# A change to a kernel

A Trainium2 kernel in raw Bass. Each change is traced through the code before it is run; then its result is given, and at the end why.

## The inputs

The reference program's inputs, by name, type and shape:

~~~text
x: float32 [8, 256, 128]
ctx_1024: float32 [8, 256, 128]
L0_attn_W_qkv: float32 [384, 128]
L0_attn_b_qkv: float32 [384]
L0_attn_W_out: float32 [128, 128]
L0_attn_b_out: float32 [128]
L0_xattn_Wq: float32 [128, 128]
L0_xattn_bq: float32 [128]
L0_xattn_Wk: float32 [128, 128]
L0_xattn_bk: float32 [128]
L0_xattn_Wv: float32 [128, 128]
L0_xattn_bv: float32 [128]
L0_ffn_scores: float32 [512, 8]
L0_ffn_expert_weights: float32 [512, 2]
L0_ffn_top_experts: int32 [512, 2]
L0_ffn_w1: float32 [128, 1024]
L0_ffn_w2: float32 [1024, 128]
L1_attn_W_qkv: float32 [384, 128]
L1_attn_b_qkv: float32 [384]
L1_xattn_Wq: float32 [128, 128]
L1_xattn_bq: float32 [128]
L1_xattn_Wk: float32 [128, 128]
L1_xattn_bk: float32 [128]
L1_xattn_Wv: float32 [128, 128]
L1_xattn_bv: float32 [128]
L1_xattn_Wo: float32 [128, 128]
L1_xattn_bo: float32 [128]
L1_ffn_routing_token: float32 [128]
L1_ffn_gamma_l: float32 [128]
L1_ffn_w1_l: float32 [64, 128]
L1_ffn_b1_l: float32 [64]
L1_ffn_w2_l: float32 [128, 64]
L1_ffn_b2_l: float32 [128]
L1_ffn_gamma_h: float32 [128]
L1_ffn_w1_h: float32 [512, 128]
L1_ffn_b1_h: float32 [512]
L1_ffn_w2_h: float32 [128, 512]
L1_ffn_b2_h: float32 [128]
~~~

## The kernel

This version passes the check below. Parts that the changes do not touch are left out, as marked.

~~~python
import concourse.bass as bass
from concourse import mybir
from contextlib import ExitStack
import numpy as np
fp32 = mybir.dt.float32
bf16 = mybir.dt.bfloat16
int32 = mybir.dt.int32
ALU = mybir.AluOpType
ACT = mybir.ActivationFunctionType
AX = mybir.AxisListType
B, S, D = 8, 256, 128
P = 128
NT = S // P
H, DH = 16, 8
G = 4
NG = H // G
EPS = 1e-5
L = 4
FT = 4
NF = 8
NC = 5
KEFF = 144.0
TOPK = 128
NEVER = -3e38
X = 0
BLOCKS = (25, 24)
LEVEL0 = 62.0
SHIFT_AT = (2, 4)
# ... lines 29 to 38 stand in the diff
        def sb(name, shape, dt=fp32):
            return ctx.enter_context(nc.sbuf_tensor(name + "_sb", shape, dt))
        def ps(name, shape, dt=fp32):
            return ctx.enter_context(nc.psum_tensor(name, shape, dt))
        def sem(name):
            return ctx.enter_context(nc.semaphore(name))
        x_all = sb("x_all", [P, B * NT, D])
        ctxT = sb("ctxT", [P, B * S])
        ident = sb("ident", [P, P])
        ident_bf = sb("ident_bf", [P, P], bf16)
        minus_half = sb("minus_half", [P, FT])
        fill = sb("fill", [97, S], bf16)
        w_att = sb("w_att", [P, L, 4, D])
        b_qk = sb("b_qk", [P, L, 2])
        b_vo = sb("b_vo", [P, L, 2, D])
        stats = sb("stats", [P, 2, NT, 6])
        mv = sb("mv", [P, 2, NT, 2])
        rstd = sb("rstd", [P, 2, NT])
        xn = sb("xn", [P, 2, NT, D])
        xnT = sb("xnT", [P, 2, S])
        qkf = sb("qkf", [P, 2, 2, S])
        rest = sb("rest", [P, 2, S])
        parts = sb("parts", [P, 2, 2, 3, S], bf16)
        stack = sb("stack", [P, 3, 2, H, S], bf16)
        v_aug = sb("v_aug", [P, 4, NT, H, 32])
        negmax = sb("negmax", [P, 2, NT, H], bf16)
# ... lines 65 to 67 left out
        den_inv = sb("den_inv", [P, NT, H])
# ... lines 69 to 98 left out
        xr = sb("xr", [P, 2, NT, D])
        xrT = sb("xrT", [P, B * S])
        d_w1 = sb("d_w1", [P, NC, P])
        d_b1 = sb("d_b1", [P, NC])
        d_w2 = sb("d_w2", [P, NC, D])
# ... lines 104 to 106 left out
        d_hT = stack_free[:, 0:8 * NC * P].rearrange("p (u f q) -> p u f q", u=2, f=NC)
        heavy = stack_free[:, 8 * NC * P:8 * NC * P + B * S].rearrange("p (t d) -> p t d", d=D)
        rows_free = iter(range(8 * NC * P + B * S, 3 * H * S, S))
# ... lines 110 to 132 left out
        s1_ps = [ps(f"s1_ps{i}", [P, NT, S]) for i in range(2)]
        s2_ps = [ps(f"s2_ps{i}", [P, NT, S]) for i in range(2)]
        pv_ps = [ps(f"pv_ps{i}", [P, 2, S]) for i in range(2)]
        prep_ps = ps("prep_ps", [P, 2, S])
        out_ps = ps("out_ps", [P, 512])
        prep_bf = prep_ps[:, :, :].bitcast(bf16)
        scratch = [nc.dram_tensor(f"scratch{i}", [2, 3, DH, H, S], bf16).ap() for i in range(2)]
# ... lines 140 to 150 left out
        part1_ready, rest_ready, parts_ready = sem("part1_ready"), sem("rest_ready"), sem("parts_ready")
# ... lines 152 to 154 left out
        s1_psum, max_ready, maxT_psum, maxT_ready = sem("s1_psum"), sem("max_ready"), sem("maxT_psum"), sem("maxT_ready")
        max_in = [[sem(f"max_in{i}{hf}") for hf in range(2)] for i in range(3)]
        s2_psum, exp_ready, pv_psum, uT_ready = sem("s2_psum"), sem("exp_ready"), sem("pv_psum"), sem("uT_ready")
# ... lines 158 to 169 left out
        d_in, d_folded, s_tok_ready, z_stats_ready, z_mv_ready, z_ready, rn_step, rn_ready = (
            sem("d_in"), sem("d_folded"), sem("s_tok_ready"), sem("z_stats_ready"), sem("z_mv_ready"), sem("z_ready"), sem("rn_step"), sem("rn_ready"))
        xr_ready, xrT_psum, xrT_ready, light_bias = sem("xr_ready"), sem("xrT_psum"), sem("xrT_ready"), sem("light_bias")
        d_h_psum, d_h_ready, d_y_psum, light_done, heavy_copied, heavy_ready = (
            sem("d_h_psum"), sem("d_h_ready"), sem("d_y_psum"), sem("light_done"), sem("heavy_copied"), sem("heavy_ready"))
# ... lines 175 to 188 left out
                return item(i + 3)
            return None
        def v_count(n):
            return n + 1 if n < B else max(B, n + 1 - B)
        def in_middle(n):
            return B + AHEAD <= n < 3 * B + AHEAD_C
        def ahead(i, d):
            return [n for n in (i + d, i + d + 1) if n - i == d + (n >= 3 * B) and in_middle(n)]
        FFN_STEP = B + 5
        def steps_of(lo):
            return range(-3, B) if lo == 0 else range(B - 1, 2 * B + 2)
        def item(m):
            return m if m < B else m + 2 * B
        def batch(n):
            return n % B if n < 2 * B else (n + FT // NT) % B
        def tiles(n):
            return slice(NT * batch(n), NT * batch(n) + NT)
        def last_tiles(b):
            return tiles(3 * B + b)
# ... lines 208 to 217 stand in the diff
                tiles = slice(4 * c, 4 * c + 4)
                sp.dma_start(x_all[:, tiles, :], t["x"].rearrange("b (t p) d -> p (b t) d", p=P)[:, tiles, :]).then_inc(x_in[c], 16)
            load_x(0)
            sp.dma_start(w_att[:, 0:1, :, :], t["w_att"][0:1].rearrange("l w p d -> p l w d")).then_inc(w_in, 16)
            sp.dma_start(b_qk[:, :, :], t["b_qk"]).then_inc(w_in, 16)
            sp.dma_start(b_vo[:, :, :, :].rearrange("p l w d -> p (l w d)"), t["b_vo"].rearrange("l w d -> (l w d)").partition_broadcast(P)).then_inc(w_in, 16)
            def fill_stack(s3):
                sp.dma_start(stack[6 * DH:96, s3].rearrange("p a h n -> p (a h) n"),
                             fill[6 * DH:96, :].unsqueeze(1).broadcast_to([96 - 6 * DH, 2 * H, S])).then_inc(filled[s3], 16)
                sp.dma_start(stack[96:97, s3, 1], fill[96:97, :].unsqueeze(1).broadcast_to([1, H, S])).then_inc(filled[s3], 16)
            sp.wait_ge(fill_ready, 2)
            fill_stack(0)
            load_x(1)
            sp.dma_start(w_att[:, 1:2, :, :], t["w_att"][1:2].rearrange("l w p d -> p l w d")).then_inc(w_cross_in, 16)
            def load_ctx(part):
                half = slice(part * B * S // 2, (part + 1) * B * S // 2)
                sp.dma_start(ctxT[:, half], t["ctxT"][:, half]).then_inc(ctx_in[part], 16)
            load_ctx(0)
            def load_for_later(i):
# ... lines 237 to 248 left out
                if i == 5:
                    for dst, name in ((d_w1[:, :, :], "d_w1"), (d_b1[:, :], "d_b1"), (gamma[:, :], "gamma")):
                        sp.dma_start(dst, t[name]).then_inc(d_in, 16)
                if i == 6:
                    sp.dma_start(d_w2[:, :, :], t["d_w2"]).then_inc(d_in, 16)
                    sp.dma_start(d_b2[:, :, :].rearrange("p l d -> p (l d)"), t["d_b2"].rearrange("l d -> (l d)").partition_broadcast(P)).then_inc(d_in, 16)
                    sp.dma_start(route[:, :], t["route"].partition_broadcast(P)).then_inc(d_in, 16)
            def bounce(n):
                u, s3 = n % 2, n % 3
                sp.wait_ge(parts_ready, n + 1)
                if n >= 2:
                    sp.wait_ge(stacked[(n - 2) % 3], 96 * ((n - 2) // 3 + 1))
                sp.dma_start(scratch[u].rearrange("a j d h n -> (d h) (a j) n"),
                             parts[:, u].rearrange("p a j n -> p (a j) n")).then_inc(scratch_in[u], 16)
            def load_stack(n):
                u, s3 = n % 2, n % 3
                sp.wait_ge(scratch_in[u], 16 * (n // 2 + 1))
                if n >= 3:
                    sp.wait_ge(s2_psum, H * (n - 2))
                for r, m, j in ((0, 3, 0), (3, 2, 1), (5, 1, 2)):
                    sp.dma_start(stack[DH * r:DH * (r + m), s3, 1], scratch[u][1, 0:m].rearrange("j d h n -> (j d) h n")
                                 ).then_inc(stacked[s3], 16)
                    sp.dma_start(stack[DH * r:DH * (r + m), s3, 0].rearrange("p h n -> p (h n)"),
                                 scratch[u][0, j:j + 1].rearrange("j d h n -> j d (h n)").broadcast_to([m, DH, H * S])
# ... lines 273 to 297 left out
        def _(pool):
# ... lines 299 to 301 left out
            pool.affine_select(out=ident[:, :], in_=ident[:, :], compare_op=ALU.not_equal, fill=1.0, base=0,
                               pattern=[[-1, P]], channel_multiplier=1).then_inc(pool_const, 1)
            pool.wait_ge(pool_const, 3)
            pool.tensor_copy(ident_bf[:, :], ident[:, :]).then_inc(pool_const, 1)
            pool.memset(causal[:, :], 0.0).then_inc(causal_step, 1)
            pool.wait_ge(causal_step, 1)
            pool.affine_select(out=causal[:, :], in_=causal[:, :], compare_op=ALU.is_ge, fill=-1e30, base=0,
                               pattern=[[-1, P]], channel_multiplier=1).then_inc(causal_step, 1)
            def rstd_step_(n):
                u = n % 2
                pool.wait_ge(mv_ready, NT * (n + 1))
                pool.tensor_scalar(rstd[:, u, :], mv[:, u, :, 1], EPS, None, ALU.add).then_inc(rstd_step, 1)
                pool.wait_ge(rstd_step, n + 1)
                pool.tensor_tensor(rstd[:, u, :], rstd[:, u, :], minus_half[:, 0:NT], ALU.pow).then_inc(rstd_ready, 1)
            def add_bias(m):
                n = item(m)
                l = n // B
                if m == 0:
                    pool.wait_ge(w_in, 48)
# ... lines 321 to 334 stand in the diff
            def z_norms(b):
                if b == 0:
                    pool.wait_ge(d_in, 96)
                pool.wait_ge(z_mv_ready, NT * (b + 1))
                rs, rn, var = z_rstd[:, b, :], rnorm[:, b, :], z_mv[:, b, :, 1]
                pool.tensor_scalar(rs, var, EPS, None, ALU.add).then_inc(rn_step, 1)
                pool.wait_ge(rn_step, 5 * b + 1)
                pool.tensor_tensor(rs, rs, minus_half[:, 0:NT], ALU.pow).then_inc(rn_step, 1)
                pool.wait_ge(rn_step, 5 * b + 2)
                pool.tensor_tensor(rn, var, rs, ALU.mult).then_inc(rn_step, 1)
                pool.wait_ge(rn_step, 5 * b + 3)
                pool.tensor_tensor(rn, rn, rs, ALU.mult).then_inc(rn_step, 1)
                pool.wait_ge(rn_step, 5 * b + 4)
                pool.tensor_scalar(rn, rn, float(D), 1e-24, ALU.mult, ALU.max).then_inc(rn_step, 1)
                pool.wait_ge(rn_step, 5 * b + 5)
                pool.tensor_tensor(rn, rn, minus_half[:, 0:NT], ALU.pow).then_inc(rn_ready, 1)
                pool.wait_ge(z_ready, b + 1)
                x2 = x_all[:, last_tiles(b), :]
                pool.tensor_tensor(x2, x2, d_b2[:, 1:2, :].broadcast_to([P, NT, D]), ALU.add).then_inc(light_bias, 1)
            def f_rstd_step():
                pool.wait_ge(f_mv_ready, FT)
                pool.tensor_scalar(f_rstd[:, :], f_mv[:, :, 1], EPS, None, ALU.add).then_inc(f_rstd_ready, 1)
                pool.wait_ge(f_rstd_ready, 1)
                pool.tensor_tensor(f_rstd[:, :], f_rstd[:, :], minus_half[:, :], ALU.pow).then_inc(f_rstd_ready, 1)
            for lo in MANY:
                if lo == B:
                    for n in range(B, 3 * B + AHEAD_C):
                        rstd_step_(n)
                        if n == B + 6:
                            f_rstd_step()
                for n in range(lo, lo + B):
                    if n < B or n >= B + AHEAD_C:
                        rstd_step_(item(n))
# ... lines 368 to 374 stand in the diff
            for b in range(3, B):
                z_norms(b)
            for b in range(B):
                pool.wait_ge(heavy_copied, b + 1)
                h2 = heavy[:, NT * b:NT * b + NT, :]
                pool.tensor_tensor(h2, h2, d_b2[:, 0:1, :].broadcast_to([P, NT, D]), ALU.add).then_inc(heavy_ready, 1)
        @block.scalar
        def _(act):
            def exps(n, h):
                c = H * n + h
                act.wait_ge(s2_psum, c + 1)
                if c >= 8:
                    act.wait_ge(pv_psum, c // G - 1)
                act.activation(probT[:, c % 8], s2_ps[c % 2][:, :, :], ACT.Exp, scale=DH ** -0.5).then_inc(exp_ready, 1)
            def xnT_copy(n):
                bank = pv_ps[0] if in_middle(n) else prep_ps
                act.wait_ge(xnT_psum, n + 1)
                if n >= 2:
                    if (n - 2) // B == 1:
# ... lines 394 to 397 left out
            def qk_copy(n):
                act.wait_ge(qk_psum, n + 1)
                if n >= 2:
                    if B <= n - 2 < 3 * B:
                        act.wait_ge(sc_psum, n - 2 - B + 1)
                    else:
                        act.wait_ge(parts_ready, many(n - 2) + 1)
                if n == 0:
                    act.wait_ge(w_in, 48)
                for a in range(1 if n // B == 1 else 2):
                    act.activation(qkf[:, n % 2, a, :], prep_ps[:, a, :], ACT.Identity,
                                   bias=b_qk[:, n // B, a:a + 1]).then_inc(qk_ready, 2 if n // B == 1 else 1)
            def kv_copy(b):
                act.wait_ge(kv_psum, b + 1)
                act.activation(k_ctx[:, S * b:S * b + S], s2_ps[b % 2][:, 0, :], ACT.Identity,
                               bias=b_qk[:, 1, 1:2]).then_inc(kv_copied, 1)
                act.activation(v_ctx[:, b].rearrange("p t d -> p (t d)"), s2_ps[b % 2][:, 1, :], ACT.Copy).then_inc(kv_copied, 1)
            def max_copy(n, hf):
                act.wait_ge(maxT_psum, 2 * n + hf + 1)
                if n >= 2:
                    act.wait_ge(max_in[(n - 2) % 3][hf], 16 * ((n - 2) // 3 + 1))
                act.activation(maxrow[:, n % 2, hf, :], prep_bf[0:8, 0, 0:S], ACT.Copy).then_inc(maxT_ready, 1)
            def u_copy(n, gb):
                act.wait_ge(pv_psum, NG * n + 2 * gb + 2)
                if n >= 2:
                    act.wait_ge(u_psum, 2 * (n - 1))
                act.activation(uT[:, n % 2, 2 * gb:2 * gb + 2, :], pv_ps[gb][:, :, :], ACT.Copy).then_inc(uT_ready, 1)
# ... lines 425 to 430 stand in the diff
                    act.wait_ge(y_psum, n - 1)
                act.activation(oT[:, n % 2, :], out_ps[:, 0:S], ACT.Copy).then_inc(oT_ready, 1)
            def softmax_exps(n):
                r = n - B
                act.wait_ge(bias_ready, r + 1)
                if r >= 2:
                    act.wait_ge(probT_psum, r - 1)
                for k in range(NT):
                    w = P if n >= 2 * B and k == 0 else S
                    act.activation(prob[:, r % 2, k, 0:w], s1_ps[r % 2][:, k, 0:w], ACT.Exp, bias=negbias[:, r % 2, k:k + 1],
                                   scale=D ** -0.5, accum_out=den[:, r % 2, k:k + 1]).then_inc(prob_ready, 1)
            def probT_copy(n):
                r = n - B
                w = 3 * P if n >= 2 * B else 4 * P
                act.wait_ge(probT_psum, r + 1)
                if r >= 2:
                    act.wait_ge(o1_psum, r - 1)
                act.activation(probT1[:, r % 2, 0:w], s2_ps[r % 2][:, :, :].rearrange("p t q -> p (t q)")[:, 0:w],
                               ACT.Copy).then_inc(probT_ready, 1)
# ... lines 450 to 452 left out
            def expert_gelus(first, end):
                for f in range(first, end):
                    act.wait_ge(f_h_psum, f + 1)
                    act.activation(f_hT[:, f, :], s2_ps[f % 2][:, :, :].rearrange("p t q -> p (t q)"),
                                   ACT.Gelu_apprx_tanh).then_inc(f_h_ready, 1)
            for lo in MANY:
                if lo == B:
                    for i in range(B, 3 * B + 1):
                        expert = i == FFN_STEP
                        for st in T['am'] if not expert else 'tsqx':
# ... lines 463 to 465 left out
                                if i == B:
                                    u_copy(B - 1, 1)
                            if st == 's':
                                if expert:
                                    f_xnT_copy()
                                    expert_gelus(0, 4)
                                elif i < 3 * B:
                                    softmax_exps(i)
                            if st == 'q':
                                for n in ahead(i, 1):
                                    qk_copy(n)
                                if expert:
                                    expert_gelus(4, 6)
                            if st == 'x':
                                for n in ahead(i, 2):
                                    xnT_copy(n)
                                if expert:
                                    expert_gelus(6, NF)
# ... lines 484 to 502 stand in the diff
                            qk_copy(x)
                        if h == T['uc0'] and has(i, lo):
                            u_copy(i, 0)
                        if h == T['mc0'] and has(i + 1, lo):
                            max_copy(i + 1, 0)
                        if h == T['oc'] and has(i - 1, lo):
                            oT_copy(i - 1)
                        if h == T['xrc'] and lo == B and has(i - 3, lo):
                            xrT_copy(i - 3 - B)
            def shift_exp(j):
                act.wait_ge(shifted_ready, j + 1)
                act.activation(e_row[:, :], shifted[:, :], ACT.Exp).then_inc(e_ready, 1)
            def branch_copies(q):
                for b in (2 * q, 2 * q + 1):
                    act.wait_ge(d_y_psum, 2 * b + 1)
# ... lines 518 to 534 stand in the diff
                if q >= 1:
                    branch_copies(q - 1)
            branch_copies(3)
        @block.vector
        def _(dve):
            dve.memset(fill[0:96, :], 0.0).then_inc(fill_ready, 1)
            dve.memset(fill[96:97, :], 1.0).then_inc(fill_ready, 1)
            def prepare_v_aug(slots, count):
                dve.memset(v_aug[:, slots].rearrange("p s t h d -> p (s t h d)"), 0.0).then_inc(v_aug_ready, 1)
                dve.wait_ge(v_aug_ready, count + 1)
                dve.memset(v_aug[:, slots, :, :, DH:DH + 1].rearrange("p s t h d -> p (s t h) d"), 1.0).then_inc(v_aug_ready, 1)
            prepare_v_aug(slice(0, 2), 0)
            def ln_stats(n):
                u, l = n % 2, n // B
                if l == 0 and n % 2 == 0:
                    dve.wait_ge(x_in[n // 2], 16)
                if l == 1:
                    dve.wait_ge(x_ready, n - B + 1)
                if l == 2:
# ... lines 554 to 557 left out
                    dve.wait_ge(x_mid, n - 2 * B + 1)
                for k in range(NT):
                    dve.bn_stats(stats[:, u, k, :], x_all[:, tiles(n).start + k, :]).then_inc(stats_ready, 1)
                for k in range(NT):
                    dve.wait_ge(stats_ready, NT * n + k + 1)
                    dve.bn_aggr(mv[:, u, k, :], stats[:, u, k, :]).then_inc(mv_ready, 1)
            def ln_apply(n):
                u = n % 2
                dve.wait_ge(rstd_ready, n + 1)
                if n >= 2:
                    dve.wait_ge(xnT_psum, n - 1)
                for k in range(NT):
                    i = dve.tensor_scalar(xn[:, u, k, :], x_all[:, tiles(n).start + k, :], mv[:, u, k, 0:1], rstd[:, u, k:k + 1],
                                          ALU.subtract, ALU.mult)
                    if k == NT - 1:
                        i.then_inc(xn_ready, 1)
            def part1(m):
                u = m % 2
                dve.wait_ge(qk_ready, 2 * item(m) + 2)
# ... lines 577 to 582 stand in the diff
                if m == 0:
                    dve.wait_ge(w_in, 48)
                if m in (0, 2):
                    dve.wait_ge(v_aug_ready, m + 2)
                if m >= 4:
                    dve.wait_ge(pv_psum, NG * (m - 3))
                bank = pv_ps[1] if in_middle(n) else prep_ps
                for k in range(NT):
                    i = dve.tensor_tensor(v_aug[:, m % 4, k, :, 0:DH], bank[:, 0, k * D:(k + 1) * D].rearrange("p (h d) -> p h d", d=DH),
                                          b_vo[:, n // B, 0, :].rearrange("p (h d) -> p h d", d=DH), ALU.add)
                    if k == NT - 1:
                        i.then_inc(v_ready, 1)
            def row_max(n, h):
                c = H * n + h
                dve.wait_ge(s1_psum, c + 1)
                if h == 0 and n >= 2:
                    dve.wait_ge(maxT_psum, 2 * (n - 1))
                dve.tensor_reduce(negmax[:, n % 2, :, h], s1_ps[c % 2][:, :, :], axis=AX.X, op=ALU.max,
                                  negate=True).then_inc(max_ready, 1)
            def normalise(n, k):
# ... lines 603 to 609 left out
                dve.tensor_tensor(o_tok[:, u, k, :].rearrange("p (h d) -> p h d", d=DH), u4[:, :, 0:DH],
                                  den_inv[:, k, :].unsqueeze(2).broadcast_to([P, H, DH]), ALU.mult).then_inc(o_ready, 1)
# ... lines 612 to 624 left out
            def softmax_bias(n):
                r = n - B
                sc = s1_ps[r % 2]
# ... lines 628 to 656 left out
            def f_norm():
# ... lines 658 to 664 left out
                for k in range(FT):
                    dve.tensor_scalar(f_xn[:, k, :], x_all[:, k, :], f_mv[:, k, 0:1], f_rstd[:, k:k + 1],
                                      ALU.subtract, ALU.mult).then_inc(f_xn_ready, 1)
# ... lines 668 to 682 left out
            def z_apply(b):
                dve.wait_ge(rn_ready, b + 1)
                for k in range(NT):
                    i = dve.tensor_scalar(z[:, b % 2, k, :], x_all[:, last_tiles(b).start + k, :], z_mv[:, b, k, 0:1], z_rstd[:, b, k:k + 1],
                                          ALU.subtract, ALU.mult)
                i.then_inc(z_ready, 1)
            def z_route(b):
                if b == 0:
                    dve.wait_ge(d_in, 96)
# ... lines 692 to 700 left out
                for k in range(NT):
                    i = dve.tensor_scalar(xr[:, b % 2, k, :], z[:, b % 2, k, :], rnorm[:, b, k:k + 1], None, ALU.mult)
                i.then_inc(xr_ready, 1)
            def fold_gamma():
                dve.wait_ge(d_in, 96)
                dve.tensor_scalar(d_w1[:, 0:NC - 1, :], d_w1[:, 0:NC - 1, :], gamma[:, 0:1], D ** 0.5, ALU.mult, ALU.mult).then_inc(d_folded, 1)
                dve.tensor_scalar(d_w1[:, NC - 1, :], d_w1[:, NC - 1, :], gamma[:, 1:2], D ** 0.5, ALU.mult, ALU.mult).then_inc(d_folded, 1)
# ... lines 708 to 710 left out
            for lo in MANY:
                if lo == B:
                    fold_gamma()
                    for i in range(B, 3 * B + 1):
                        for st in T['dm']:
# ... lines 716 to 742 left out
                        if i == B + T['fn']:
                            f_norm()
                kv_done = 0 if lo == 0 else B
                for i in steps_of(lo):
                    x = prepared(i, lo)
                    for h in range(H):
                        ln = x if lo else i + 3
                        if h == T['ls'] and ln is not None:
# ... lines 751 to 753 left out
                        if h == T['la'] and ln is not None:
# ... lines 755 to 757 left out
                        if h == T['n0'] and has(i - 1, lo):
                            normalise(i - 1, 0)
                        if h == T['n1'] and has(i - 1, lo):
                            normalise(i - 1, 1)
                        if h == T['p1'] and x is not None and has(i + 3, lo):
                            part1(i + 3)
                        if h == T['vc'] and x is not None:
                            if has(i + 3, lo):
                                v_copy(i + 3)
                        if h == T['rs'] and has(i - 1, lo):
                            residual(i - 1)
                        if lo == B and has(i - 2, lo):
                            if h == T['zs']:
                                z_norm_stats(i - 2 - B)
                            if h == T['za']:
                                z_apply(i - 2 - B)
                            if h == T['zr']:
# ... lines 775 to 782 left out
            def reshift():
                dve.tensor_scalar(shifted[:, :], s_row[:, :], shift[:, 0:1], TOP, ALU.subtract, ALU.min).then_inc(shifted_ready, 1)
# ... lines 785 to 796 left out
            for j, count in enumerate(BLOCKS):
                for _ in range((T['th0'], T['th1'])[j]):
# ... lines 799 to 801 left out
                for k in range(count):
# ... lines 803 to 807 left out
                    if halves < 2 * (TOPK // 8) - sum((T['th0'], T['th1'])[j + 1:]):
# ... lines 809 to 865 left out
        def _(pe):
# ... lines 867 to 885 left out
            def kv_project(b):
# ... lines 887 to 893 left out
                pe.matmul(s2_ps[b % 2][:, 0, :], w_att[:, 1, 1, :], ctxT[:, first:first + S], start=True, stop=True)
                for k in range(NT):
                    i = pe.matmul(s2_ps[b % 2][:, 1, k * D:(k + 1) * D], ctxT[:, first + k * P:first + (k + 1) * P], w_att[:, 1, 2, :],
# ... lines 897 to 905 left out
            def scores_for_max(n, h):
                c, s3 = H * n + h, n % 3
# ... lines 908 to 911 left out
                if c >= 2:
                    pe.wait_ge(max_ready, c - 1)
                for k in range(NT):
                    i = pe.matmul(s1_ps[c % 2][:, k, :], stack[0:96, s3, 0, h, k * P:(k + 1) * P], stack[0:96, s3, 1, h, :],
                                  start=True, stop=True)
                i.then_inc(s1_psum, 1)
            def max_transpose(n, hf):
                pe.wait_ge(max_ready, H * n + 8 * hf + 8)
# ... lines 920 to 922 left out
            def scores(n, h):
                c, s3 = H * n + h, n % 3
# ... lines 925 to 928 left out
                for k in range(NT):
                    i = pe.matmul(s2_ps[c % 2][:, k, :], stack[0:97, s3, 1, h, k * P:(k + 1) * P], stack[0:97, s3, 0, h, :],
                                  start=True, stop=True)
                i.then_inc(s2_psum, 1)
            def weighted_sum(n, g):
                pe.wait_ge(exp_ready, H * n + G * (g + 1))
# ... lines 935 to 948 left out
                else:
                    pe.wait_ge(o_ready, 2 * n + 1)
                for g in range(NG):
                    i = pe.transpose(out_ps[:, g * P:(g + 1) * P], uT[:, n % 2, g, k * P:(k + 1) * P], ident[:, :])
                i.then_inc(u_psum, 1)
            def o_transpose(n):
                pe.wait_ge(o_ready, 2 * n + 2)
                for k in range(NT):
                    i = pe.transpose(out_ps[:, k * P:(k + 1) * P], o_tok[:, n % 2, k, :], ident[:, :])
                i.then_inc(oT_psum, 1)
            def xr_transpose(b):
                pe.wait_ge(xr_ready, b + 1)
                for k in range(NT):
                    i = pe.transpose(prep_ps[:, 0, k * P:(k + 1) * P], xr[:, b % 2, k, :], ident[:, :])
                i.then_inc(xrT_psum, 1)
            def out_project(n):
                pe.wait_ge(oT_ready, n + 1)
                for k in range(NT):
# ... lines 967 to 972 stand in the diff
                if r >= 2:
                    pe.wait_ge(prob_ready, NT * (r - 1))
                for k in range(NT):
                    w = P if n >= 2 * B and k == 0 else S
                    keys = k_ctx[:, S * batch(n):S * batch(n) + S] if n < 2 * B else qkf[:, u, 1, 0:w]
                    i = pe.matmul(s1_ps[r % 2][:, k, 0:w], qkf[:, u, 0, k * P:(k + 1) * P], keys, start=True, stop=True)
                i.then_inc(sc_psum, 1)
            def prob_tiles(n):
                tiles = [(0, 0), (1, 0), (1, 1)] if n >= 2 * B else [(0, 0), (1, 0), (1, 1), (0, 1)]
                return [(q, k, c * P) for c, (q, k) in enumerate(tiles)]
            def prob_transpose(n):
                r = n - B
                pe.wait_ge(prob_ready, NT * (r + 1))
                if r >= 2:
                    pe.wait_ge(probT_ready, r - 1)
                bank = s2_ps[r % 2][:, :, :].rearrange("p t q -> p (t q)")
                for q, k, c in prob_tiles(n):
                    i = pe.transpose(bank[:, c:c + P], prob[:, r % 2, q, k * P:(k + 1) * P], ident[:, :])
# ... lines 991 to 1017 left out
            def expert_up(f):
                if f >= 2:
                    pe.wait_ge(f_h_ready, f - 1)
                pe.matmul(s2_ps[f % 2][:, :, :].rearrange("p t q -> p (t q)"), f_w1[:, f, :], f_xnT[:, :],
# ... lines 1022 to 1030 left out
            for lo in MANY:
                if lo == B:
                    for i in range(B, 3 * B + 1):
                        if i == B:
                            weighted_sum(B - 1, 3)
                            pe.wait_ge(max_ready, H * B)
# ... lines 1037 to 1044 left out
                        ups = 2
                        for st in T['pm']:
# ... lines 1047 to 1060 left out
                            if st == 'x':
# ... lines 1062 to 1066 left out
                                if i == B:
                                    u_transpose(B - 1, 1)
                                    pe.wait_ge(exp_ready, H * B)
                            if st == 'v':
                                for n in ahead(i, 1):
                                    if n >= 2 * B:
                                        pe.wait_ge(v_ready, v_count(n - 1))
                                        v_project(n)
                            if st == 'p':
                                if expert:
                                    while ups < NF:
                                        expert_up(ups)
                                        ups += 1
                                    pe.wait_ge(f_h_ready, NF)
                                if B <= i < 3 * B:
                                    prob_transpose(i)
                            if expert and st != 'p':
                                for _ in range(2):
                                    if ups < NF:
                                        expert_up(ups)
                                        ups += 1
                        if i == B:
# ... lines 1089 to 1094 stand in the diff
                    x = prepared(i, lo)
                    if i == B:
                        pe.wait_ge(probT_ready, 2 * B)
                        pe.wait_ge(xnT_ready, 3 * B + AHEAD_C)
                        pe.wait_ge(v_ready, v_count(3 * B + AHEAD_C - 1))
                        pe.wait_ge(x_mid, 2 * B)
                    if x == B:
                        pe.wait_ge(w_rest_in, 16)
                    for h in range(H):
                        if (i, h) == (0, 0):
                            pe.wait_ge(kv_copied, 2 * B)
                        if has(i, lo):
# ... lines 1107 to 1112 stand in the diff
                            if prep_free:
                                pe.wait_ge(*prep_free)
                            max_transpose(i, 1)
                            prep_free = (maxT_ready, 2 * i + 2)
                        if h == T['ut0'] and has(i - 1, lo):
                            u_transpose(i - 1, 0)
                        if h == T['xt'] and x is not None:
                            if prep_free:
                                pe.wait_ge(*prep_free)
                            xn_transpose(x)
                            prep_free = (xnT_ready, x + 1)
                        if h % 4 == T['wg'] and h >= 4 and has(i, lo):
                            weighted_sum(i, (h - 4) // 4)
                        if h == T['ut1'] and has(i - 1, lo):
                            u_transpose(i - 1, 1)
                        if h == T['qk'] and x is not None:
                            qk_project(x)
                            prep_free = (qk_ready, 2 * (x + 1))
                        if h == T['ot'] and has(i - 1, lo):
                            o_transpose(i - 1)
                        if h == T['mt0'] and has(i + 1, lo):
                            if prep_free:
# ... lines 1135 to 1141 stand in the diff
                            if prep_free:
                                pe.wait_ge(*prep_free)
                            v_project(x)
                            prep_free = (v_ready, v_count(x))
                        if h == T['op'] and has(i - 1, lo):
                            out_project(i - 1)
                        if h == T['xr'] and lo == B and has(i - 2, lo) and i - 2 < lo + B - 1:
                            if prep_free:
                                pe.wait_ge(*prep_free)
                            xr_transpose(i - 2 - B)
                            prep_free = (xrT_ready, i - 2 - B + 1)
            pe.wait_ge(x_ready, 2 * B)
            pe.wait_ge(v_ready, v_count(4 * B - 1))
            pe.wait_ge(maxT_ready, 4 * B)
# ... lines 1156 to 1169 stand in the diff
                    i = pe.transpose(pv_ps[1][:, 0, k * B:(k + 1) * B], weight[:, k * P:(k + 1) * P], ident[0:B, 0:B])
                i.then_inc(w_psum, 1)
            def down(q):
                pe.wait_ge(xrT_ready, B)
                for e in range(2):
                    b = 2 * q + e
                    pe.wait_ge(d_h_ready, NC * (q + 1))
                    if b >= 2:
                        pe.wait_ge(light_done, b - 1)
                        pe.wait_ge(heavy_copied, b - 1)
                    toks = [slice((NT * e + k) * P, (NT * e + k + 1) * P) for k in range(NT)]
                    for k in range(NT):
                        for f in range(NC - 1):
                            i = pe.matmul(heavy_bank(b)[:, k, :], d_hT[:, q % 2, f, toks[k]], d_w2[:, f, :],
                                          start=(f == 0), stop=(f == NC - 2))
                    i.then_inc(d_y_psum, 1)
                    if b == B - 1:
                        weight_transpose()
                    pe.wait_ge(light_bias, b + 1)
                    for k in range(NT):
                        pe.matmul(light_bank(b)[:, k, :], ident[:, :], x_all[:, last_tiles(b).start + k, :], start=True, stop=False)
# ... lines 1191 to 1198 stand in the diff
                i = pe.transpose(pv_ps[0][0:B, 0, k * P:(k + 1) * P], s_tok[:, :, k], ident[:, :])
# ... lines 1200 to 1205 stand in the diff
def laid_out(i):
    def pad(a, axis):
        return np.concatenate([a, np.zeros(a.shape[:axis] + (P - a.shape[axis],) + a.shape[axis + 1:], a.dtype)], axis)
    perm = np.arange(D).reshape(H, DH).T.reshape(-1)
    wqkv = i["L0_attn_W_qkv"].T
    bqkv = i["L0_attn_b_qkv"]
    out = {"x": i["x"], "ctxT": i["ctx_1024"].reshape(B * S, D).T}
    none, nob = np.zeros((D, D), np.float32), np.zeros(D, np.float32)
    w3, b3 = i["L1_attn_W_qkv"].T, i["L1_attn_b_qkv"]
    out["w_att"] = np.stack([
        np.stack([wqkv[:, 0:D][:, perm], wqkv[:, D:2 * D][:, perm], wqkv[:, 2 * D:], i["L0_attn_W_out"].T]),
        np.stack([i["L0_xattn_Wq"], i["L0_xattn_Wk"], i["L0_xattn_Wv"], none]),
        np.stack([w3[:, 0:D], w3[:, D:2 * D], w3[:, 2 * D:], none]),
        np.stack([i["L1_xattn_Wq"][:, perm], i["L1_xattn_Wk"][:, perm], i["L1_xattn_Wv"], i["L1_xattn_Wo"]])])
    out["b_qk"] = np.stack([np.stack([bqkv[0:D][perm], bqkv[D:2 * D][perm]], -1),
                            np.stack([i["L0_xattn_bq"], i["L0_xattn_bk"]], -1),
                            np.stack([b3[0:D], b3[D:2 * D]], -1),
                            np.stack([i["L1_xattn_bq"][perm], i["L1_xattn_bk"][perm]], -1)], 1)
    out["b_vo"] = np.stack([np.stack([bqkv[2 * D:], i["L0_attn_b_out"]]), np.stack([i["L0_xattn_bv"], nob]),
# ... lines 1225 to 1228 left out
    out["d_w1"] = np.concatenate([i["L1_ffn_w1_h"].T, pad(i["L1_ffn_w1_l"].T, 1)], 1).reshape(D, NC, P)
    out["d_w2"] = np.concatenate([i["L1_ffn_w2_h"].T, pad(i["L1_ffn_w2_l"].T, 0)], 0).reshape(NC, P, D).transpose(1, 0, 2)
    out["d_b1"] = np.concatenate([i["L1_ffn_b1_h"], pad(i["L1_ffn_b1_l"], 0)]).reshape(NC, P).T
# ... lines 1232 to 1245 left out
~~~

## The check

Each version is built for the chip and then run in the instruction-level simulator with its race detector on. The run must end, and the outputs must be finite and agree with the reference within bounds. A version can fail by a data race, a semaphore race, a deadlock, NaN or inf, wrong values, a read of memory that it has not written, or a refusal by the build. The simulator fills memory that was never written with NaN and refuses most reads of bytes that still belong to an earlier tile.

## Change 1, to the kernel above

~~~diff
--- before.py
+++ after.py
@@ -29,10 +29,11 @@
 TOP = 80.0
 LN2 = float(np.log(2.0))
 KV_AT = {-2: (9, 14), -1: (1, 3, 6, 9, 12, 15)}
+FIRST = (0, B)
 AHEAD = 2
 AHEAD_C = 3
 SELF = (0, 2)
-T = {'pm': 'sqwxvp', 'am': 'tsqx', 'dm': 'blrva', 'sha': 2, 'shb': 4, 'th0': 4, 'th1': 4, 'fn': 3, 'ws3': 1, 'mt1': 2, 'ut0': 4, 'xt': 5, 'ut1': 6, 'qk': 8, 'ot': 10, 'mt0': 10, 'v': 13, 'op': 14, 'xr': 15, 'mc1': 3, 'uc1': 3, 'xc': 6, 'qc': 9, 'uc0': 11, 'mc0': 11, 'oc': 12, 'xrc': 0, 'ls': 0, 'la': 2, 'n0': 5, 'n1': 7, 'p1': 10, 'vc': 14, 'rs': 15, 'zs': 1, 'za': 6, 'zr': 8, 'wg': 1}
+T = {'up': [2, 5, 8, 12, 14], 'kv': [25, 30, 33, 35, 38, 41, 44, 47], 'pm': 'sqwxvp', 'am': 'tsqx', 'dm': 'blrva', 'sha': 2, 'shb': 4, 'th0': 4, 'th1': 4, 'fn': 3, 'ws3': 1, 'mt1': 2, 'ut0': 4, 'xt': 5, 'ut1': 6, 'qk': 8, 'ot': 10, 'mt0': 10, 'v': 13, 'op': 14, 'xr': 15, 'mc1': 3, 'uc1': 3, 'xc': 6, 'qc': 9, 'uc0': 11, 'mc0': 11, 'oc': 12, 'xrc': 0, 'ls': 0, 'la': 2, 'n0': 5, 'n1': 7, 'p1': 10, 'vc': 14, 'rs': 15, 'zs': 1, 'za': 6, 'zr': 8, 'wg': 1}
 def build(nc, t):
     ctx = ExitStack()
     with ctx:
@@ -208,10 +209,20 @@
         def many(n):
             return n if n < B else n - 2 * B
         out_ps2 = out_ps[:, :].rearrange("p (t q) -> p t q", q=S)
+        def up_bank(c):
+            return (s1_ps if c < NC else s2_ps)[c % 2][:, :, :].rearrange("p t q -> p (t q)")
         def heavy_bank(b):
             return s1_ps[b % 2][:, 0, :].rearrange("p (t d) -> p t d", d=D)
         def light_bank(b):
             return (prep_ps, out_ps2)[b % 2][:, 0, :].rearrange("p (t d) -> p t d", d=D)
+        def split(eng, m):
+            n, u = m, m % 2
+            eng.wait_ge(part1_ready, n + 1)
+            eng.tensor_tensor(rest[:, :, :], qkf[:, u], parts[:, u, :, 0, :], ALU.subtract).then_inc(rest_ready, 1)
+            eng.tensor_tensor(parts[:, u, :, 1, :], qkf[:, u], parts[:, u, :, 0, :], ALU.subtract).then_inc(rest_ready, 1)
+            eng.wait_ge(rest_ready, 2 * n + 2)
+            eng.tensor_tensor(parts[:, u, :, 2, :], rest[:, :, :], parts[:, u, :, 1, :], ALU.subtract).then_inc(parts_ready, 1)
+            eng.wait_ge(parts_ready, n + 1)
         @block.sync
         def _(sp):
             def load_x(c):
@@ -321,14 +332,6 @@
                 pool.wait_ge(xn_ready, n + 1)
                 x2 = x_all[:, tiles(n), :]
                 pool.tensor_tensor(x2, x2, b_vo[:, l, 1:2, :].broadcast_to([P, NT, D]), ALU.add).then_inc(biased, 1)
-            def split(m):
-                n, u = m, m % 2
-                pool.wait_ge(part1_ready, n + 1)
-                pool.tensor_tensor(rest[:, :, :], qkf[:, u], parts[:, u, :, 0, :], ALU.subtract).then_inc(rest_ready, 1)
-                pool.tensor_tensor(parts[:, u, :, 1, :], qkf[:, u], parts[:, u, :, 0, :], ALU.subtract).then_inc(rest_ready, 1)
-                pool.wait_ge(rest_ready, 2 * n + 2)
-                pool.tensor_tensor(parts[:, u, :, 2, :], rest[:, :, :], parts[:, u, :, 1, :], ALU.subtract).then_inc(parts_ready, 1)
-                pool.wait_ge(parts_ready, n + 1)
             def v_ctx_bias(b):
                 pool.wait_ge(kv_copied, 2 * b + 2)
                 pool.tensor_tensor(v_ctx[:, b], v_ctx[:, b], b_vo[:, 1, 0:1, :].broadcast_to([P, NT, D]), ALU.add).then_inc(v_ctx_ready, 1)
@@ -368,7 +371,8 @@
                     add_bias(n)
                     if lo == B and n >= lo + 5:
                         z_norms(n - lo - 5)
-                    split(n)
+                    if n not in FIRST:
+                        split(pool, n)
                     if lo == 0 and B // 2 > n - 3 >= 0:
                         v_ctx_bias(2 * (n - 3))
                         v_ctx_bias(2 * (n - 3) + 1)
@@ -425,6 +429,12 @@
             def xrT_copy(b):
                 act.wait_ge(xrT_psum, b + 1)
                 act.activation(xrT[:, S * b:S * b + S], prep_ps[:, 0, :], ACT.Copy).then_inc(xrT_ready, 1)
+            def hidden(q, f):
+                c = NC * q + f
+                act.wait_ge(d_h_psum, c + 1)
+                if q >= 2:
+                    act.wait_ge(d_y_psum, 4 * (q - 1))
+                act.activation(d_hT[:, q % 2, f, :], up_bank(c), ACT.Gelu, bias=d_b1[:, f:f + 1]).then_inc(d_h_ready, 1)
             def oT_copy(n):
                 act.wait_ge(oT_psum, n + 1)
                 if n >= 2:
@@ -484,19 +494,26 @@
                                     softmax_exps(i)
                                 if i == B:
                                     oT_copy(B - 1)
+                ups = 0
                 kv_done = 0 if lo == 0 else B
                 for i in steps_of(lo):
                     x = prepared(i, lo)
                     for h in range(H):
                         if has(i, lo):
                             exps(i, h)
+                        if i == 2 * B and h in T['up']:
+                            if ups == 0:
+                                act.wait_ge(d_in, 96)
+                                act.wait_ge(s2_psum, 2 * H * B)
+                            hidden(0, ups)
+                            ups += 1
                         if h == T['mc1'] and has(i, lo):
                             max_copy(i, 1)
                         if h == T['uc1'] and has(i - 1, lo):
                             u_copy(i - 1, 1)
                         if h == T['xc'] and x is not None:
                             xnT_copy(x)
-                        if h in KV_AT.get(i, ()):
+                        if (i + 3) * H + h in T['kv']:
                             kv_copy(kv_done)
                             kv_done += 1
                         if h == T['qc'] and x is not None:
@@ -518,17 +535,12 @@
                     act.activation(heavy[:, NT * b:NT * b + NT, :], heavy_bank(b), ACT.Copy).then_inc(heavy_copied, 1)
                     act.wait_ge(d_y_psum, 2 * b + 2)
                     act.activation(x_all[:, last_tiles(b), :], light_bank(b), ACT.Copy).then_inc(light_done, 1)
-            act.wait_ge(d_in, 96)
             for q in range(4):
                 for f in range(NC):
-                    c = NC * q + f
                     if (q, f) == (T['sha'], T['shb']):
                         shift_exp(1)
-                    act.wait_ge(d_h_psum, c + 1)
-                    if q >= 2:
-                        act.wait_ge(d_y_psum, 4 * (q - 1))
-                    act.activation(d_hT[:, q % 2, f, :], s2_ps[c % 2][:, :, :].rearrange("p t q -> p (t q)"), ACT.Gelu,
-                                   bias=d_b1[:, f:f + 1]).then_inc(d_h_ready, 1)
+                    if q >= 1:
+                        hidden(q, f)
                 if q == 0:
                     xrT_copy(B - 1)
                     shift_exp(0)
@@ -577,6 +589,8 @@
                 if m >= 2:
                     dve.wait_ge(scratch_in[u], 16 * (m // 2))
                 dve.tensor_copy(parts[:, u, :, 0, :], qkf[:, u]).then_inc(part1_ready, 1)
+                if m in FIRST:
+                    split(dve, m)
             def v_copy(m):
                 n = item(m)
                 dve.wait_ge(v_psum, v_count(n))
@@ -967,6 +981,13 @@
                     i = pe.matmul(out_ps[:, k * D:(k + 1) * D], oT[:, n % 2, k * P:(k + 1) * P], w_att[:, item(n) // B, 3, :],
                                   start=True, stop=True)
                 i.then_inc(y_psum, 1)
+            def up(q, chunks=range(NC)):
+                for f in chunks:
+                    c = NC * q + f
+                    if c >= 2:
+                        pe.wait_ge(d_h_ready, c - 1)
+                    pe.matmul(up_bank(c), d_w1[:, f, :], xrT[:, 2 * S * q:2 * S * (q + 1)],
+                              start=True, stop=True).then_inc(d_h_psum, 1)
             def scores_one(n):
                 r, u = n - B, n % 2
                 pe.wait_ge(qk_ready, 2 * n + 2)
@@ -1089,6 +1110,7 @@
                             o_transpose(B - 1)
                             out_project(B - 1)
                     pe.wait_ge(prob_ready, NT * 2 * B)
+                ups = 0
                 prep_free = (qk_ready, 2 * (3 * B + AHEAD_C)) if lo else None
                 kv_done = 0 if lo == 0 else B
                 for i in steps_of(lo):
@@ -1107,6 +1129,13 @@
                             scores(i, h)
                         if has(i + 1, lo):
                             scores_for_max(i + 1, h)
+                        if i == 2 * B and h in T['up']:
+                            if ups == 0:
+                                pe.wait_ge(d_folded, 2)
+                                pe.wait_ge(xrT_ready, 2)
+                                pe.wait_ge(max_ready, 2 * H * B)
+                            up(0, [ups])
+                            ups += 1
                         if h == T['ws3'] and has(i - 1, lo):
                             weighted_sum(i - 1, 3)
                         if h == T['mt1'] and has(i, lo):
@@ -1135,7 +1164,7 @@
                                 pe.wait_ge(*prep_free)
                             max_transpose(i + 1, 0)
                             prep_free = (maxT_ready, 2 * (i + 1) + 1)
-                        if h in KV_AT.get(i, ()):
+                        if (i + 3) * H + h in T['kv']:
                             kv_project(kv_done)
                             kv_done += 1
                         if h == T['v'] and x is not None and x // B != 1:
@@ -1156,14 +1185,6 @@
             pe.wait_ge(max_ready, 2 * H * B)
             pe.wait_ge(exp_ready, 2 * H * B)
             pe.wait_ge(uT_ready, 4 * B)
-            def up(q):
-                pe.wait_ge(xrT_ready, 2 * q + 2)
-                for f in range(NC):
-                    c = NC * q + f
-                    if c >= 2:
-                        pe.wait_ge(d_h_ready, c - 1)
-                    pe.matmul(s2_ps[c % 2][:, :, :].rearrange("p t q -> p (t q)"), d_w1[:, f, :], xrT[:, 2 * S * q:2 * S * (q + 1)],
-                              start=True, stop=True).then_inc(d_h_psum, 1)
             def weight_transpose():
                 pe.wait_ge(weight_ready, 1)
                 for k in range(NT):
@@ -1191,8 +1212,6 @@
                         i = pe.matmul(light_bank(b)[:, k, :], d_hT[:, q % 2, NC - 1, toks[k]], d_w2[:, NC - 1, :],
                                       start=False, stop=True)
                     i.then_inc(d_y_psum, 1)
-            pe.wait_ge(d_folded, 2)
-            up(0)
             xr_transpose(B - 1)
             pe.wait_ge(s_tok_ready, NT * B)
             for k in range(NT):
@@ -1200,6 +1219,7 @@
             i.then_inc(s_row_psum, 1)
             for q in range(5):
                 if 1 <= q < 4:
+                    pe.wait_ge(xrT_ready, 2 * q + 2)
                     up(q)
                 if q >= 1:
                     down(q - 1)
~~~

### Trace

1. Hunks in order.
   - `FIRST = (0, B)` and `T['up']`, `T['kv']` are added.
   - `up_bank` is added: s1_ps for c < 5, else s2_ps. `split` becomes shared and takes an engine; it touches rest, parts, qkf, rest_ready and parts_ready.
   - Pool loses its own `split` and skips n in FIRST.
   - ACT gains `hidden(q, f)`, run for q = 0 at step i = 16; it touches d_hT, d_h_psum and d_h_ready. `KV_AT` is replaced by `T['kv']` on ACT.
   - ACT's tail loses its `d_in` wait and its q = 0 gelus.
   - DVE's `part1` calls `split(dve, m)` for m in FIRST.
   - PE gains `up(q, chunks)`, run for q = 0 at i = 16, and the same kv change. PE's tail loses the old `up`, the `d_folded` wait and `up(0)`; the `xrT_ready` wait moves to the q loop.

2. kv. `KV_AT` gives -2: 9, 14, which is 16+9 = 25 and 30. It gives -1: 1, 3, 6, 9, 12, 15, which is 33, 35, 38, 41, 44, 47. The new list is the same. For lo = 8, i starts at 7, so the sum is at least 160 and never matches.

3. Split on DVE. Is `rest`, a single buffer, now shared unsafely?
   - m = 0: DVE increments part1_ready to 1, writes rest and parts[1], waits rest_ready 2, writes parts[2], then waits parts_ready 1. Pool's `split(1)` waits part1_ready 2, which DVE reaches only after that last wait.
   - m = 8: Pool's `split(7)` must be over. DVE has by then processed the attention of batch 7, whose scores need the stack that bounce(7) feeds after parts_ready 8. `split(9)` waits part1_ready 10, after DVE's wait on parts_ready 9.
   - The increments of rest_ready and parts_ready therefore stay ordered although two engines make them. Inputs and output all start at partition 0 in SBUF, which is legal on DVE.

4. Pool without split(0) and split(8). The next items on Pool have their own waits: `mv_ready` in `rstd_step_`, and `xn_ready, n + 1` in `add_bias`. For rstd slot 0 at n = 2, mv_ready 6 is incremented by DVE after `ln_apply(0)`. No ordering is lost there.

5. up(0) at i = 16, banks. Each up_bank is 512 fp32, one bank.
   - c = 0 writes s1_ps[0] and c = 1 writes s1_ps[1], both behind `max_ready, 2 * H * B` = 256, so every row_max read has ended.
   - c = 2 waits d_h_ready 1, c = 3 waits 2, c = 4 waits 3.
   - c = 5 goes to s2_ps[1] in the tail, behind exp_ready 256. c = 7 waits 6 and reuses s2_ps[1] after hidden c = 5.
   - `heavy_bank` uses s1_ps in down(0), behind d_h_ready 5.
   - The banks close.

6. up(0) operands. xrT columns 0 to 511 come from xrT_copy(0) and (1), behind xrT_ready 2. d_w1 is behind d_folded 2, which follows d_in 96. d_b1 is behind ACT's own d_in 96 (six DMAs of 16).

7. hidden writes d_hT, which the code carves from stack_free. Is the stack still being read? u = 0 takes 2560 floats, 10240 bytes, inside slot 0 (16384 bytes), the slot of n = 15. ACT waits s2_psum 256, so all scores are done. d_h_psum 1 follows PE's max_ready 256, so all scores_for_max are done. The loads were consumed by those matmuls. This closes.

8. Deadlock at i = 16?
   - PE: h1 weighted_sum(15,3), h2 up0, h4 u_transpose, h5 up1, h6 u_transpose, h8 up2, h10 o_transpose, h12 up3, h14 up4 then out_project, h15 xr_transpose(6).
   - ACT: h2 hidden0, h3 u_copy(15,1), h5, h8, h12 hidden3 then oT_copy(15), h14 hidden4; then at i = 17, h0, xrT_copy(6).
   - hidden0 needs only up0. u_transpose needs u_copy after it. hidden3 needs up3, which follows o_transpose; that needs DVE after the u_transposes. out_project needs oT_copy, which ACT reaches after hidden3. up4 needs d_h_ready 3. No cycle.

9. Tail of PE, with the removed `up(0)`. What did its waits cover for its neighbour `xr_transpose(B - 1)`?
   - Old order: up(0), then xr_transpose(7). Old up(0) at c = 4 waited `d_h_ready, c - 1` = 3. Those gelus stood on ACT after the whole loop, hence after xrT_copy(6) at i = 17, h = 0. The Trainium skill states that ScalarE is strict FIFO, so d_h_ready 3 implied that copy was over.
   - New order: all five d_h_ready increments of q = 0 come at i = 16, before xrT_copy(6), so they say nothing about it.

10. Remaining waits before the new xr_transpose(7). At i = 16, h = 15, PE runs xr_transpose(6) into `prep_ps[:, 0, ...]` and sets `prep_free = (xrT_ready, 7)`. At i = 17 the guard `i - 2 < lo + B - 1` is 15 < 15, false, and no other prep_ps user runs, so prep_free is never awaited. The tail waits are x_ready 16, v_ready, maxT_ready 32, max_ready 256, exp_ready 256 and uT_ready 32. The last u_copy is at ACT i = 16, h = 3, before xrT_copy(6); the others reach no later on ACT than oT_copy(15) at h = 12, which is also before xrT_copy(6). Those lines are consecutive in print, and the last three of them also in the hunk.

11. Could xr_ready 8 carry the order? `xr_transpose` waits only `xr_ready, b + 1` = 8. DVE produces it in z_route(7) from z and rnorm, with Pool's z_norms before it. Some lines of z_route are left out. The xr slot for b = 7 was last used by b = 5, so its reuse calls for nothing beyond xr_transpose(5), and neither Pool's nor DVE's printed waits involve xrT_copy(6). `xrT_ready, 4` in the q loop stands after the transpose and is too small.

12. So PE's write of prep_ps[:, 0] by xr_transpose(7) and ACT's read of it by xrT_copy(6), which waits only xrT_psum 7, have nothing between them. It is the same bank and the same bytes. The Trainium skill's PSUM page says a TensorE write and a ScalarE read of one bank and quadrant at once collide with no arbitration.

13. Weighing. The split move, the banks and the d_hT aliasing all close. The lost order on prep_ps is structural and holds whatever the timing, and a race detector reports it even if the values come out right. The forecast is a data race on prep_ps between xr_transpose(7) and xrT_copy(6).

Verdict before the run: it fails with a data race (chance of passing: 6 in 100).

### Result

The version failed with a data race.

~~~text
PsumBankConflict: PSUM bank conflict (core 0): PE WRITE(prep_ps) and the earlier Activation READ(prep_ps) both use PSUM bank 6, partitions 0-31, and nothing orders them: the earlier instruction is Activation instruction #509 and engine PE is only synchronized with Activation instructions through #507.
Prior Instruction I-2115 : ACT Activation wait:S[xrT_psum]>=7 out=[dt.float32@xrT_sb_set+1536:[[2048, 128], [1, 256]]] in=[dt.float32@prep_ps_set:[[512, 128], [1, 256]], 0, 1, 0] func=ActivationFunctionType.Copy  update:S[xrT_ready]++1
Current Instruction I-7352 :  PE Matmult wait:S[xr_ready]>=8 out=[dt.float32@prep_ps_set:[[512, 128], [1, 128]]] in=[dt.float32@ident_sb_set:[[128, 128], [1, 128]], dt.float32@xr_sb_set+256:[[512, 128], [1, 128]]] start_tensor_calc=True stop_tensor_calc=True is_transpose=True tile_size=(128, 128) tile_position=(0, 0) 
~~~

## Trying a fix

Steps 9 to 12 found it. The current instruction is `xr_transpose(B - 1)` on PE, waiting only `xr_ready` 8; the prior one, Activation #509, is `xrT_copy(6)`, which reads `prep_ps` bank 6. PE is synchronized only through #507. The tail needs `xrT_ready` 7 before that transpose.

~~~diff
--- before.py
+++ after.py
@@ -1213,4 +1213,5 @@
                                       start=False, stop=True)
                     i.then_inc(d_y_psum, 1)
+            pe.wait_ge(xrT_ready, B - 1)
             xr_transpose(B - 1)
             pe.wait_ge(s_tok_ready, NT * B)
~~~

Seven increments of `xrT_ready` are the copies of batches 0 to 6, so PE writes `prep_ps` only after the last read. `xrT_copy(6)` needs `xrT_psum` 7, which PE supplies at i = 16, h = 15, so no cycle arises; the eighth increment follows the new wait. `down` still waits for all eight. The small remaining risk is a second lost order in left-out lines that this conflict hid. Chance of passing: 92 in 100.

The patched version passed the check.

The passing run confirms that waiting for 7 increments of `xrT_ready` before `xr_transpose(B - 1)` cures the fault, and that the check found no second lost order; the patched version was not run on a chip. The wait adds no more order than the shared bank needs, and the early q = 0 work stays. `pe.wait_ge(*prep_free)` at the same place would wait for the same count.

## Why change 1 failed

The deciding rule is on the Trainium skill's PSUM page: a TensorE write and a ScalarE read of one bank and quadrant are not arbitrated, so a semaphore must order them. Before the change the tail's `up(0)` supplied that order by its wait for `d_h_ready` 3, since those gelus followed the copy on ACT. An overlap on a chip would raise `PSUM_COLLISION` and could spoil the data that the copy reads; this version was not run on a chip.

The trace in hindsight. The forecast was right, and for the real cause. Step 9 decided it: it asked what the removed `up(0)` had ordered for its neighbour. Step 10 then showed that the recorded `prep_free` is never awaited.

Recounted and in agreement: the kv list 25 to 47, `d_in` 96 from six DMAs, the 10240 bytes of d_hT against 16384, `max_ready` 256, the h order of step 8, and `xrT_ready` 4 at q = 1.

Step 11 could not see part of z_route. The message settles that doubt, since with the wait on `xr_ready` 8 PE was still not synchronized with the copy. Step 3's account of m = 8 rests partly on left-out middle lines; the patched version keeps that code and passes.

To carry over. When a block of work is moved, list which later instructions relied on its semaphore waits for memory that they share with another engine, a PSUM bank or any other buffer. Check that the increments still come after that engine's last conflicting access, or that another wait gives the order. A recorded guard such as `prep_free` orders nothing unless some later line awaits it.
